# A change to a kernel

A Trainium2 kernel in Tile for eight cores. Each change is traced through the code before it is run; then its result is given, and at the end why.

## The inputs

From the reference program:

~~~python
kernel_name = 'mk_conv_preact_d1_conv_nchw128_1e71f8'
~~~

The reference program's inputs, by name, type and shape, before any split over the cores:

~~~text
x: bfloat16 [1, 128, 224, 224]
L0_conv_b_rel_table: bfloat16 [169, 4]
L0_conv_b_qkv_w: bfloat16 [384, 128]
L0_conv_b_proj_w: bfloat16 [128, 128]
L0_conv_b_proj_b: bfloat16 [128]
L0_conv_b_ln_g: bfloat16 [128]
L0_conv_b_ln_b: bfloat16 [128]
L0_conv_b_fc1_w: bfloat16 [512, 128]
L0_conv_b_fc1_b: bfloat16 [512]
L0_conv_b_fc2_w: bfloat16 [128, 512]
L0_conv_b_fc2_b: bfloat16 [128]
L0_conv_g_rel_table: bfloat16 [3969, 4]
L0_conv_g_qkv_w: bfloat16 [384, 128]
L0_conv_g_proj_w: bfloat16 [128, 128]
L0_conv_g_proj_b: bfloat16 [128]
L0_conv_g_ln_g: bfloat16 [128]
L0_conv_g_ln_b: bfloat16 [128]
L0_conv_g_fc1_w: bfloat16 [512, 128]
L0_conv_g_fc1_b: bfloat16 [512]
L0_conv_g_fc2_w: bfloat16 [128, 512]
L0_conv_g_fc2_b: bfloat16 [128]
~~~

## The kernel

This version passes the check below. Parts that the changes do not touch are left out, as marked.

~~~python
import numpy as np
import concourse.bass as bass
from concourse import mybir
BF = mybir.dt.bfloat16
F32 = mybir.dt.float32
AF = mybir.ActivationFunctionType
OP = mybir.AluOpType
ET = mybir.EngineType
ALL = [list(range(8))]
SQ = float(np.sqrt(32.0))
NF = 6272
SH = 25.0
LIM = 60.0
def input_shard_spec():
    return {}
def kernel(tc, ins, outs):
    nc = tc.nc
    act, vec, pool, pe, sp = nc.scalar, nc.vector, nc.gpsimd, nc.tensor, nc.sync
    pid = nc.partition_id()
    act.preload_act_table_set("natural_log_exp_and_others")
    W = {k[8:]: v for k, v in ins.items() if k != "x"}
    xf = ins["x"][:, :, :, :].rearrange("o c h w -> (o c) (h w)")
    xu = xf.rearrange("p (c u) -> p c u", u=392)
    of = outs[0][:, :, :, :].rearrange("o c h w -> (o c) (h w)")
# ... lines 25 to 33 left out
    blk[113:] = 0.0
    dlt = np.zeros((128, 49))
    for p in range(49):
        dlt[p, p] = dlt[64 + p, p] = -1.0
    aug = np.zeros((128, 1))
    aug[32] = aug[64] = 1.0
    cdat = np.concatenate([eye, eye - 1.0 / 128, np.tile(np.eye(32)[::-1], (4, 1)), np.ones((128, 32)),
                           np.full((128, 1), 1.0 / 128), np.zeros((128, 31)), flip, blk, dlt, -eye, aug, np.kron(np.eye(4), np.eye(32)[::-1]), np.kron(np.eye(2), np.ones((64, 64)))], 1)
# ... lines 42 to 48 stand in the diff
    R1 = nc.dram_tensor("R1", [8, 128, 128 * 28], BF)
    open_pools = []
    def enter(cm):
        open_pools.append(cm)
        return cm.__enter__()
    cst = enter(tc.tile_pool(name="cst", bufs=1))
    S_pool = enter(tc.tile_pool(name="S", bufs=2, space=bass.MemoryType.PSUM))
    A_pool = enter(tc.tile_pool(name="A", bufs=2, space=bass.MemoryType.PSUM))
    M_pool = enter(tc.tile_pool(name="M", bufs=2, space=bass.MemoryType.PSUM))
    def mt():
        return M_pool.tile([128, 512], F32, name="mt")
    def at():
        return A_pool.tile([128, 512], F32, name="at")
    def st():
        return S_pool.tile([128, 2, 512], F32, name="st")
    cb = cst.tile([128, 1042], BF, name="cb")
    gr = cst.tile([128, 128], F32, name="gr")
    ident, cmat, i4, ones = cb[:, 0:128], cb[:, 128:256], cb[:, 256:288], cb[:, 288:320]
    inv = cb[:, 320:321]
    flp = cb[:, 352:480]
# ... lines 69 to 106 stand in the diff
        act.dma_start(out=pw[:], in_=W[pf + "_proj_w"][:, :])
        f1 = wp.tile([128, 4, 128], BF, name="f1" + pf)
        act.dma_start(out=f1[:], in_=W[pf + "_fc1_w"][:, :].rearrange("(j e) i -> e j i", j=4))
        f2 = wp.tile([128, 512], BF, name="f2" + pf)
        act.dma_start(out=f2[:], in_=W[pf + "_fc2_w"][:, :])
        v = wp.tile([128, 4], BF, name="v" + pf)
        for i, n in enumerate(["_proj_b", "_ln_g", "_ln_b", "_fc2_b"]):
# ... lines 114 to 119 stand in the diff
        pe.matmul(ps[:, 384:512], pw[:], cmat, start=True, stop=True)
        w4 = cst.tile([128, 4, 128], BF, name="w4" + pf)
        vec.tensor_copy(w4[:], ps[:].rearrange("p (j f) -> p j f", j=4))
        r["q"], r["k"], r["v"], r["p"] = (w4[:, j, :] for j in range(4))
        ps = mt()
        for j in range(4):
            pe.matmul(ps[:, j * 128:(j + 1) * 128], f2[:, j * 128:(j + 1) * 128], ident, start=True, stop=True)
        w2t = wp.tile([128, 4, 128], BF, name="w2t" + pf)
        vec.tensor_copy(w2t[:], ps[:].rearrange("p (j f) -> p j f", j=4))
        ps = mt()
# ... lines 130 to 142 left out
        vec.tensor_scalar(out=tf[:, 1, :], in0=tf[:, 0, :], scalar1=gf[:, 1:2], scalar2=None, op0=OP.mult)
# ... lines 144 to 148 left out
        on = wp.tile([128, 128], BF, name="on" + pf)
# ... lines 150 to 153 left out
            vec.tensor_scalar(out=bc[:, i, :], in0=on[:], scalar1=s, scalar2=None, op0=OP.mult)
        pc = ps[:, 256:384]
        pe.matmul(pc, bc[:, 0, :], nhl[:, 0, :], start=True, stop=False)
        pe.matmul(pc, bc[:, 0, :], nhl[:, 1, :], start=False, stop=False)
        for j in range(4):
            pe.matmul(pc, bc[:, 2 + j, :], w2t[:, j, :], start=False, stop=False)
        pe.matmul(pc, bc[:, 1, :], ident, start=False, stop=True)
        cr = cst.tile([128, 128], F32, name="cr" + pf)
# ... lines 162 to 379 stand in the diff
            return cm.__enter__()
        p2 = enter2(tc.tile_pool(name="p2", bufs=1))
        kvp = enter2(tc.tile_pool(name="kvp", bufs=4))
        kv1 = enter2(tc.tile_pool(name="kv1", bufs=2))
# ... lines 384 to 391 stand in the diff
            Wq2 = p2.tile([128, 35, 32], BF, name="Wq2")
            Wf = rp.tile([128, 63 * 32], BF, name="Wf", bufs=1)
            for h in range(4):
                sp.dma_start(out=Wf[32 * h:32 * h + 32, :].rearrange("p (u j) -> p u j", j=32), in_=bass.AP(Ts[:].tensor, h * 3969, [[1, 32], [63, 63], [1, 32]]))
            vec.tensor_copy(Wk[:].rearrange("p u j -> p (u j)"), Wf[:, bass.ds(half * 512, 1504)])
            vec.tensor_copy(Wk2[:].rearrange("p u j -> p (u j)"), Wf[:, bass.ds(pid * 128, 1120)])
            Wg = rp.tile([128, 63 * 32], BF, name="Wg", bufs=1)
# ... lines 399 to 406 stand in the diff
                        yflat[:, bass.ds(arow * 112 + half * 3584, 3584)].rearrange("p (r b j) -> p r j b", r=16, b=7))
        Y0 = p2.tile([128, 7, 1024], BF, name="Y0")
        for r in range(2):
            vec.tensor_copy(Y0[:].rearrange("p b (r j) -> p r b j", r=32)[:, 16 * r:16 * r + 16],
                            yflat[:, bass.ds(arow * 112 + 3584 * r, 3584)].rearrange("p (r b j) -> p r b j", r=16, b=7))
        xr1 = zo1 = p2.tile([128, 128, 28], BF, name="zo1")
        sp.dma_start(out=xr1[:], in_=xu[:, :, bass.ds(pid * 28, 28)])
        pool.tensor_tensor(out=xr1[:], in0=xr1[:], in1=wg["c"][:].unsqueeze(2).to_broadcast([128, 128, 28]), op=OP.add)
# ... lines 415 to 435 left out
        def g_v(src, vt):
            for t in range(2):
# ... lines 438 to 441 left out
                dst, sr = vt[:, t * 4:t * 4 + 4, :], ps[:].rearrange("p (j f) -> p j f", j=4)
# ... lines 443 to 451 left out
        def g_sq(kt):
            sq = rp.tile([128, 2, 1024], BF, name="ksq", bufs=1)
# ... lines 454 to 456 left out
        def g_rep(kt, sq, rep):
# ... lines 458 to 476 left out
            src = r1
            for n, dst in ((256, sq[:, :, 512:768]), (128, rep)):
# ... lines 479 to 486 left out
                src = dst
        def g_shift(kt, rep, qa, n, qt, proj, wq):
# ... lines 489 to 491 left out
            for qb in range(0, nb, 1 if exact else 2):
                if exact:
                    mx = rp.tile([128, 4, 2], F32, name="mx2")
                    for h in range(4):
                        hp, hh = h // 2, h % 2
# ... lines 497 to 548 left out
        def rowkv(a):
            yt = ytp.tile([128, 20, 8, 49], BF, name="Yt")
# ... lines 551 to 573 left out
            with tc.collective(replica_groups=ALL, shared_outs=[KV[a][:, :, :]], sems=1) as cc:
                (s0,) = cc.sems
                cc.remote_dma_broadcast_einops(KV[a][:, :, :], kv[:], remote_sem=s0, repeat="R p f -> S R p f")
                cc.wait_inc(s0, 16, acquire=[KV[a][:, :, :]])
# ... lines 578 to 605 left out
            yc = rp.tile([128, 512], BF, name="yc")
            act.activation(yc[:, :n], ps[:, :n], AF.Identity, bias=wg["cb"][:])
            sq = rp.tile([128, 512], BF, name="sq")
# ... lines 609 to 614 left out
            rs = rp.tile([128, 8], F32, name="rs")
# ... lines 616 to 624 left out
        def tail1():
            for c in range(7):
                def emit(j, pz, rs, c=c):
                    u = c * 4 + j
                    vec.scalar_tensor_tensor(out=zo1[:, :, u], in0=pz, scalar=rs, in1=xr1[:, :, u], op0=OP.mult, op1=OP.add)
                yield from g_tail(O2[:, c * 512:(c + 1) * 512], Yq1[:, c * 512:(c + 1) * 512], 512, emit)
            with tc.collective(replica_groups=ALL, shared_outs=[R1[:, :, :]], sems=1) as cc:
                (s0,) = cc.sems
                cc.remote_dma_broadcast_einops(R1[:, :, :], zo1[:].rearrange("p c u -> p (c u)"), remote_sem=s0, repeat="R p f -> S R p f")
                cc.wait_inc(s0, 16, acquire=[R1[:, :, :]])
# ... lines 635 to 650 left out
        def tail2(a):
# ... lines 652 to 654 left out
                def emit(j, pz, rs, c0=c0):
                    u = c0 // 128 + j
                    vec.scalar_tensor_tensor(out=zo[:, :, u], in0=pz, scalar=rs, in1=d["xr"][:, :, u], op0=OP.mult, op1=OP.add)
# ... lines 658 to 660 left out
            with tc.collective(replica_groups=ALL, shared_outs=[land], sems=1) as cc:
                (s0,) = cc.sems
                cc.remote_dma_broadcast_einops(land, zf, remote_sem=s0, repeat="R p f -> S p R f" if a == 2 else "R p f -> S R p f")
                cc.wait_inc(s0, 16, acquire=[land])
# ... lines 665 to 675 left out
        def emit_S(g, hp):
# ... lines 677 to 693 left out
            P = pp.tile([128, 2, 512], BF, name="P2")
# ... lines 695 to 699 left out
        def emit_AV(g):
            ph, b, k = groups[g]
            Ps = [state.pop((g, 0)), state.pop((g, 1))]
            if ph == 0:
                if k == 0:
                    state["av"] = (at(), at())
                av, sm = state["av"]
# ... lines 707 to 711 left out
                if k == 7:
                    lr = rp.tile([128, 512], F32, name="lr", bufs=1)
# ... lines 714 to 716 left out
                    rr = rp.tile([128, 512], BF, name="rr")
# ... lines 718 to 720 left out
            else:
# ... lines 722 to 726 left out
                av = state["av"]
                vt = wins2[b][1]
                for j in range(4):
                    kb = 4 * k + 3 - j
                    for isum in range(2):
                        for h in range(4):
                            pe.matmul(av[32 * h:32 * h + 32, isum * 128:isum * 128 + 128], ones if isum else vt[:, kb, 32 * h:32 * h + 32],
                                      Ps[h // 2][:, h % 2, j * 128:(j + 1) * 128], start=(k == 0 and j == 0 and isum == 0), stop=(k == 1 and j == 3 and isum == 1),
                                      tile_position=(0, 32 * h))
                if k == 1:
                    lr = rp.tile([128, 512], F32, name="lr", bufs=1)
# ... lines 738 to 740 left out
                    rr = rp.tile([128, 512], BF, name="rr")
# ... lines 742 to 744 left out
        jobs = []
# ... lines 746 to 757 left out
        def slot(g, left):
            act_j = sorted((j for j in jobs if j[0] <= g), key=lambda j: j[1])
            cum = 0
            rate = 0
            for j in act_j:
                cum += j[2]
                n = max((j[1] - g - 1) * 3 + left, 1)
                rate = max(rate, -(-cum // n))
            for _ in range(rate):
                live = [j for j in act_j if j[2] > 0]
                if not live:
                    break
                j = next((x for x in live if lock and x is lock[0]), live[0])
                cur[0] = j
                j[2] -= 1
                try:
                    next(j[3])
                except StopIteration:
                    j[2] = 0
                if j[2] == 0:
                    for _ in j[3]:
                        pass
                    jobs.remove(j)
        NG = len(groups)
        with tc.manual_schedule(engines={ET.PE, ET.Activation, ET.DVE}):
# ... lines 783 to 802 left out
            if not exact:
                vec.tensor_reduce(out=fm[:, 0:1], in_=flg[:], op=OP.max, axis=mybir.AxisListType.X)
                with tc.collective(replica_groups=ALL, shared_outs=[fa[:]], sems=1) as cc:
                    (s0,) = cc.sems
                    cc.remote_dma_broadcast_einops(fa[:], fm[:], remote_sem=s0, repeat="R p f -> S p R f")
                    cc.wait_inc(s0, 16, acquire=[fa[:]])
            for _ in tail2(2):
                pass
            for _ in out2(1):
                pass
        for cm in reversed(pools2):
            cm.__exit__(None, None, None)
    fm = cst.tile([128, 4], F32, name="fm")
    vec.memset(fm[:], 0.0)
    fa = cst.tile([128, 8, 4], F32, name="fa")
# ... lines 818 to 832 stand in the diff
~~~

## The check

Each version is built for the chip and then run in the instruction-level simulator with its race detector on. The run must end, and the outputs must be finite and agree with the reference within bounds. A version can fail by a data race, a semaphore race, a deadlock, NaN or inf, wrong values, a read of memory that it has not written, or a refusal by the build. The simulator fills memory that was never written with NaN and refuses most reads of bytes that still belong to an earlier tile. Tile gives a tile its slot at its first write; tiles of one tag take their slots in the order in which the code first writes them, while other ready work may be reordered; a deadlock over slots is found when the kernel is built. The race detector takes semaphore waits and drains, with what follows from them, as order. Queue order serves between TensorE's matmuls and transposes, except in the row-tile case below; on another engine it does not order a compute instruction's write after an earlier compute instruction's read, whatever the distance. It also counts as data races, when nothing orders them, two engines on one PSUM bank and 32-partition quadrant, reads included; two matmuls from different row tiles of one tiling mode into one bank and quadrant; and two Pool instructions in which different Q7 cores both read or both write the same 16 partitions, the cores being counted from each operand's start partition. A wait on an engine's compute instruction covers its earlier compute instructions. Most reads of SBUF or PSUM bytes last written under another tensor's name are refused, padding included.

## Change 1, to the kernel above

~~~diff
--- before.py
+++ after.py
@@ -42,7 +42,6 @@
     c_bf = nc.inline_tensor(cdat.astype(ml_dtypes.bfloat16), name="c_bf")
     c_gr = nc.inline_tensor(grp, name="c_gr")
     Ts = nc.dram_tensor("Ts", [4 * 63 * 63], BF)
-    YT = nc.dram_tensor("YT", [128, 7840], BF)
     G2 = [nc.dram_tensor(f"G2_{a}", [8, 128, 980], BF) for a in range(3)]
     KV = [nc.dram_tensor(f"KV_{a}", [8, 128, 3328], BF) for a in range(3)]
     R2 = [nc.dram_tensor(f"R2_{a}", [8, 128, 896], BF) for a in range(2)]
@@ -69,38 +68,13 @@
     flp4, blk64 = cb[:, 786:914], cb[:, 914:1042]
     blk2, dl49, nident = cb[:, 480:608], cb[:, 608:657], cb[:, 657:785]
     ytp = enter(tc.tile_pool(name="ytp", bufs=1))
-    y1c = tc.tile_pool(name="y1p", bufs=1)
-    y1p = y1c.__enter__()
-    Y1 = y1p.tile([128, 128, 49], BF, name="Y1")
-    s1 = tc.tile_pool(name="s1", bufs=1)
-    s1c = s1
-    s1 = s1.__enter__()
-    s1r = tc.tile_pool(name="s1r", bufs=3)
-    s1rc = s1r
-    s1r = s1r.__enter__()
-    xo = s1.tile([128, NF], BF, name="xo")
-    for p in range(4):
-        sp.dma_start(out=xo[:, p * 1568:(p + 1) * 1568], in_=xf[:, bass.ds(pid * NF + p * 1568, 1568)])
+    wplc = tc.tile_pool(name="wpl", bufs=1)
+    wpl = wplc.__enter__()
     act.dma_start(out=cb[:], in_=c_bf[:, :])
     act.dma_start(out=gr[:], in_=c_gr[:, :])
-    nch = 16
-    stt = s1.tile([128, nch, vec.BN_STATS_DIM], F32, name="stt")
-    for i in range(nch):
-        vec.bn_stats(stt[:, i, :], xo[:, i * 392:(i + 1) * 392])
-    mv = s1.tile([128, 2], F32, name="mv")
-    vec.bn_aggr(mv[:], stt[:])
-    mine = s1.tile([128, 2], F32, name="mine")
-    vec.tensor_copy(mine[:, 0:1], mv[:, 0:1])
-    vec.scalar_tensor_tensor(out=mine[:, 1:2], in0=mv[:, 0:1], scalar=mv[:, 0:1], in1=mv[:, 1:2], op0=OP.mult, op1=OP.add)
-    every = s1.tile([128, 8, 2], F32, name="every")
-    with tc.collective(replica_groups=ALL, shared_outs=[every[:]], sems=1) as cc:
-        (rs,) = cc.sems
-        cc.remote_dma_broadcast_einops(every[:], mine[:], remote_sem=rs, repeat="R p f -> S p R f")
-        cc.wait_inc(rs, 16, acquire=[every[:]])
     eps5 = cst.tile([128, 1], F32, name="eps5")
     vec.memset(eps5[:], 1e-5)
-    def prep(pf, wp):
-        r = {}
+    def load_w(pf, wp):
         wn = wp.tile([128, 3, 128], BF, name="wn" + pf)
         act.dma_start(out=wn[:], in_=W[pf + "_qkv_w"][:, :].rearrange("(j o) i -> o j i", j=3))
         pw = wp.tile([128, 128], BF, name="pw" + pf)
@@ -114,6 +88,9 @@
             act.dma_start(out=v[:, i:i + 1], in_=W[pf + n][:].rearrange("(p o) -> p o", o=1))
         b1 = wp.tile([128, 4], BF, name="b1" + pf)
         act.dma_start(out=b1[:], in_=W[pf + "_fc1_b"][:].rearrange("(j p) -> p j", j=4))
+        return wn, pw, f1, f2, v, b1
+    def prep(pf, wp, wn, pw, f1, f2, v, b1):
+        r = {}
         ps = mt()
         for j in range(3):
             pe.matmul(ps[:, j * 128:(j + 1) * 128], wn[:, j, :], ident, start=True, stop=True)
@@ -162,218 +139,371 @@
         vec.tensor_copy(cr[:], pc)
         r["c"] = cr
         return r
-    wb = prep("b", s1)
+    gs = cst.tile([128, 6], F32, name="gs")
     tb = W["b_rel_table"][:, :].tensor
-    braw = s1.tile([128, 49, 4], BF, name="braw")
-    vec.memset(braw[:], 0.0)
-    for w in range(2):
-        for i1 in range(7):
-            src = bass.AP(tb, i1 * 52, [[52, 7], [4, 7], [1, 28]])
-            pool.dma_start(out=braw[64 * w:64 * w + 49, 7 * i1:7 * i1 + 7, :].rearrange("p a h -> p (a h)"), in_=src)
-    B1 = s1.tile([128, 4, 8, 49], BF, name="B1")
-    B1t = s1.tile([128, 4, 8, 49], BF, name="B1t")
-    for i in range(8):
-        pool.tensor_copy(B1[:, :, i, :], braw[:].rearrange("p q h -> p h q"))
-        pool.tensor_copy(B1t[:, :, i, :], braw[:, ::-1, :].rearrange("p q h -> p h q"))
-    ps = mt()
-    pe.matmul(ps[:, 0:16], gr[:], every[:].rearrange("p r f -> p (r f)"), start=True, stop=True)
-    gs = s1.tile([128, 6], F32, name="gs")
-    vec.tensor_reduce(out=gs[:, 0:2], in_=ps[:, 0:16].rearrange("p (r f) -> p f r", f=2), op=OP.add, axis=mybir.AxisListType.X)
-    vec.tensor_mul(gs[:, 2:3], gs[:, 0:1], gs[:, 0:1])
-    vec.tensor_sub(gs[:, 2:3], gs[:, 1:2], gs[:, 2:3])
-    act.activation(gs[:, 3:4], gs[:, 2:3], AF.Ln, bias=eps5[:])
-    act.activation(gs[:, 4:5], gs[:, 3:4], AF.Exp, scale=-0.5)
-    vec.scalar_tensor_tensor(out=gs[:, 5:6], in0=gs[:, 0:1], scalar=-1.0, in1=gs[:, 4:5], op0=OP.mult, op1=OP.mult)
-    xn = s1.tile([128, NF + 512], BF, name="xn")
-    pool.memset(xn[:, NF:], 0.0)
-    for p in range(4):
-        src = xo[:, p * 1568:(p + 1) * 1568].rearrange("c (i q j) -> c i j q", i=7, q=32)
-        dst = xn[:, p * 1568:(p + 1) * 1568].rearrange("c (i j q) -> c i j q", i=7, j=7)
-        if p == 1 or p == 3:
-            act.activation(dst, src, AF.Identity, bias=gs[:, 5:6], scale=gs[:, 4:5])
-        else:
-            vec.tensor_scalar(out=dst, in0=src, scalar1=gs[:, 4:5], scalar2=gs[:, 5:6], op0=OP.mult, op1=OP.add)
-    qT = s1.tile([128, NF + 512], BF, name="qT")
-    pool.memset(qT[:, NF:], 0.0)
-    kT = s1.tile([128, NF + 512], BF, name="kT")
-    pool.memset(kT[:, NF:], 0.0)
-    V1 = s1.tile([128, 64, 128], BF, name="V1")
-    chunks = [(i * 512, min(512, NF - i * 512)) for i in range(13)]
-    for c0, n in chunks:
-        ps = mt()
-        pe.matmul(ps[:, :n], wb["q"], xn[:, c0:c0 + n], start=True, stop=True)
-        vec.tensor_scalar(out=qT[:, c0:c0 + n], in0=ps[:, :n], scalar1=SQ, scalar2=None, op0=OP.mult)
-        ps = mt()
-        pe.matmul(ps[:, :n], wb["k"], xn[:, c0:c0 + n], start=True, stop=True)
-        act.copy(kT[:, c0:c0 + n], ps[:, :n])
-    for g in range(16):
-        ps = mt()
-        for j in range(4):
-            for w in range(2):
-                pr = g * 4 + j
-                p, q = pr // 16, 2 * (pr % 16) + w
-                b0 = p * 1568 + q
-                pe.matmul(ps[64 * w:64 * w + 64, j * 128:(j + 1) * 128], xn[:, b0:b0 + 32 * 63 + 1:32], wb["v"], start=True, stop=True,
-                          tile_position=(0, 64 * w))
-        dst = V1[:, g * 4:g * 4 + 4, :]
-        src = ps[:].rearrange("p (j f) -> p j f", j=4)
-        if g % 2:
-            act.copy(dst, src)
-        else:
-            vec.tensor_copy(dst, src)
-    wg = prep("g", s1)
-    wa = {}
-    for nm in "qk":
-        t = cst.tile([128, 2, 128], BF, name="wa" + nm)
-        pool.memset(t[:], 0.0)
-        v = wg[nm].rearrange("p (a b) -> p a b", a=2)
-        vec.tensor_scalar(out=t[:, :, 0:32], in0=v[:, :, 0:32], scalar1=SQ if nm == "q" else 1.0, scalar2=None, op0=OP.mult)
-        vec.tensor_scalar(out=t[:, :, 96:128], in0=v[:, :, 32:64], scalar1=SQ if nm == "q" else 1.0, scalar2=None, op0=OP.mult)
-        wa[nm] = t
-    one32 = cst.tile([128, 1], F32, name="one32")
-    vec.tensor_copy(one32[:], cb[:, 785:786])
-    tiny = cst.tile([128, 1], F32, name="tiny")
-    vec.memset(tiny[:], 1e-37)
     half = pid % 2
     arow = pid // 2
-    tn = s1.tile([63, 63, 4], BF, name="tn")
-    act.dma_start(out=tn[:], in_=W["g_rel_table"][:, :].rearrange("(u v) h -> u v h", u=63))
-    tt = s1.tile([63, 4, 63], BF, name="tt")
-    pool.tensor_copy(tt[:], tn[:].rearrange("u v h -> u h v"))
-    act.dma_start(out=Ts[:].rearrange("(h u v) -> u h v", h=4, u=63), in_=tt[:])
-    bm = s1.tile([63, 2], F32, name="bm")
-    vec.tensor_reduce(out=bm[:, 0:1], in_=tt[:].rearrange("u h v -> u (h v)"), op=OP.max, axis=mybir.AxisListType.X)
-    vec.tensor_reduce(out=bm[:, 1:2], in_=tt[:].rearrange("u h v -> u (h v)"), op=OP.min, axis=mybir.AxisListType.X)
-    bmb = s1.tile([63, 2, 128], BF, name="bmb")
-    pb = mt()
+    wb, wg, wa, raww = {}, {}, {}, {}
+    one32 = cst.tile([128, 1], F32, name="one32")
+    tiny = cst.tile([128, 1], F32, name="tiny")
+    flg = cst.tile([128, 48], F32, name="flg")
+    nbm = cst.tile([128, 1], F32, name="nbm")
     bex = cst.tile([128, 2], F32, name="bex")
-    for i, op in ((0, OP.max), (1, OP.min)):
-        vec.tensor_scalar(out=bmb[:, i, :], in0=ones[0:63, 0:1].to_broadcast([63, 128]), scalar1=bm[:, i:i + 1], scalar2=None, op0=OP.mult)
-        pe.matmul(pb[:, 64 * i:64 * i + 63], bmb[:, i, :], ident[0:63, 0:63], start=True, stop=True)
-        vec.tensor_reduce(out=bex[:, i:i + 1], in_=pb[:, 64 * i:64 * i + 63], op=op, axis=mybir.AxisListType.X)
-    flg = cst.tile([128, 32], F32, name="flg")
-    vec.memset(flg[:], 0.0)
-    vec.tensor_sub(flg[:, 31:32], bex[:, 0:1], bex[:, 1:2])
-    nbm = cst.tile([128, 1], F32, name="nbm")
-    vec.tensor_scalar(out=nbm[:], in0=bex[:, 0:1], scalar1=-1.0, scalar2=None, op0=OP.mult)
     EB = [cst.tile([128, 4, 44, 32], BF, name="E1"), cst.tile([128, 4, 32, 32], BF, name="E2")]
-    for h in range(4):
-        raw = s1r.tile([128, 60, 32], BF, name="ebraw", bufs=1)
-        for r2 in range(4):
-            sp.dma_start(out=raw[32 * r2:32 * r2 + 32, :, :], in_=bass.AP(Ts[:].tensor, h * 3969 + (3 - r2) * 63, [[1, 32], [63, 60], [1, 32]]))
-        e = s1r.tile([128, 1920], BF, name="ebf", bufs=1)
-        for c0 in range(0, 1920, 480):
+    tn = wpl.tile([63, 63, 4], BF, name="tn")
+    def load_weights():
+        for pf in "bg":
+            raww[pf] = load_w(pf, wpl)
+        act.dma_start(out=tn[:], in_=W["g_rel_table"][:, :].rearrange("(u v) h -> u v h", u=63))
+    def setup_weights():
+        wb.update(prep("b", wpl, *raww["b"]))
+        wg.update(prep("g", wpl, *raww["g"]))
+        for nm in "qk":
+            t = cst.tile([128, 2, 128], BF, name="wa" + nm)
+            pool.memset(t[:], 0.0)
+            v = wg[nm].rearrange("p (a b) -> p a b", a=2)
+            vec.tensor_scalar(out=t[:, :, 0:32], in0=v[:, :, 0:32], scalar1=SQ if nm == "q" else 1.0, scalar2=None, op0=OP.mult)
+            vec.tensor_scalar(out=t[:, :, 96:128], in0=v[:, :, 32:64], scalar1=SQ if nm == "q" else 1.0, scalar2=None, op0=OP.mult)
+            wa[nm] = t
+        vec.tensor_copy(one32[:], cb[:, 785:786])
+        vec.memset(tiny[:], 1e-37)
+        tt = wpl.tile([63, 4, 63], BF, name="tt")
+        pool.tensor_copy(tt[:], tn[:].rearrange("u v h -> u h v"))
+        act.dma_start(out=Ts[:].rearrange("(h u v) -> u h v", h=4, u=63), in_=tt[:])
+        bm = wpl.tile([63, 2], F32, name="bm")
+        vec.tensor_reduce(out=bm[:, 0:1], in_=tt[:].rearrange("u h v -> u (h v)"), op=OP.max, axis=mybir.AxisListType.X)
+        vec.tensor_reduce(out=bm[:, 1:2], in_=tt[:].rearrange("u h v -> u (h v)"), op=OP.min, axis=mybir.AxisListType.X)
+        bmb = wpl.tile([63, 2, 128], BF, name="bmb")
+        pb = mt()
+        for i, op in ((0, OP.max), (1, OP.min)):
+            vec.tensor_scalar(out=bmb[:, i, :], in0=ones[0:63, 0:1].to_broadcast([63, 128]), scalar1=bm[:, i:i + 1], scalar2=None, op0=OP.mult)
+            pe.matmul(pb[:, 64 * i:64 * i + 63], bmb[:, i, :], ident[0:63, 0:63], start=True, stop=True)
+            vec.tensor_reduce(out=bex[:, i:i + 1], in_=pb[:, 64 * i:64 * i + 63], op=op, axis=mybir.AxisListType.X)
+        vec.memset(flg[:], 0.0)
+        vec.tensor_sub(flg[:, 31:32], bex[:, 0:1], bex[:, 1:2])
+        vec.tensor_scalar(out=nbm[:], in0=bex[:, 0:1], scalar1=-1.0, scalar2=None, op0=OP.mult)
+    def stage1(exact):
+        y1c = tc.tile_pool(name="y1p", bufs=1)
+        y1p = y1c.__enter__()
+        Y1 = y1p.tile([128, 128, 49], BF, name="Y1")
+        s1c = tc.tile_pool(name="s1", bufs=1)
+        s1 = s1c.__enter__()
+        s1rc = tc.tile_pool(name="s1r", bufs=3)
+        s1r = s1rc.__enter__()
+        xo = s1.tile([128, NF], BF, name="xo")
+        for p in range(4):
+            sp.dma_start(out=xo[:, p * 1568:(p + 1) * 1568], in_=xf[:, bass.ds(pid * NF + p * 1568, 1568)])
+        if not exact:
+            load_weights()
+            stt = s1.tile([128, 16, vec.BN_STATS_DIM], F32, name="stt")
+            for i in range(16):
+                vec.bn_stats(stt[:, i, :], xo[:, i * 392:(i + 1) * 392])
+            mv = s1.tile([128, 2], F32, name="mv")
+            vec.bn_aggr(mv[:], stt[:])
+            mine = s1.tile([128, 2], F32, name="mine")
+            vec.tensor_copy(mine[:, 0:1], mv[:, 0:1])
+            vec.scalar_tensor_tensor(out=mine[:, 1:2], in0=mv[:, 0:1], scalar=mv[:, 0:1], in1=mv[:, 1:2], op0=OP.mult, op1=OP.add)
+            every = s1.tile([128, 8, 2], F32, name="every")
+            with tc.collective(replica_groups=ALL, shared_outs=[every[:]], sems=1) as cc:
+                (rs,) = cc.sems
+                cc.remote_dma_broadcast_einops(every[:], mine[:], remote_sem=rs, repeat="R p f -> S p R f")
+                cc.wait_inc(rs, 16, acquire=[every[:]])
+            setup_weights()
             ps = mt()
-            pe.matmul(ps[:, :480], flp4, raw[:].rearrange("p u j -> p (u j)")[:, c0:c0 + 480], start=True, stop=True)
-            act.activation(e[:, c0:c0 + 480], ps[:, :480], AF.Exp, bias=nbm[:])
-        vec.tensor_copy(EB[0][:, h, :, :].rearrange("p u j -> p (u j)"), e[:, bass.ds(half * 512, 1408)])
-        vec.tensor_copy(EB[1][:, h, :, :].rearrange("p u j -> p (u j)"), e[:, bass.ds(pid * 128, 1024)])
-    O1 = s1.tile([128, NF], BF, name="O1")
-    for p in range(4):
-        for hr in range(2):
-            av = [at(), at()]
-            sm = [mt(), mt()]
-            dm = []
-            for hp in range(2):
+            pe.matmul(ps[:, 0:16], gr[:], every[:].rearrange("p r f -> p (r f)"), start=True, stop=True)
+            vec.tensor_reduce(out=gs[:, 0:2], in_=ps[:, 0:16].rearrange("p (r f) -> p f r", f=2), op=OP.add, axis=mybir.AxisListType.X)
+            vec.tensor_mul(gs[:, 2:3], gs[:, 0:1], gs[:, 0:1])
+            vec.tensor_sub(gs[:, 2:3], gs[:, 1:2], gs[:, 2:3])
+            act.activation(gs[:, 3:4], gs[:, 2:3], AF.Ln, bias=eps5[:])
+            act.activation(gs[:, 4:5], gs[:, 3:4], AF.Exp, scale=-0.5)
+            vec.scalar_tensor_tensor(out=gs[:, 5:6], in0=gs[:, 0:1], scalar=-1.0, in1=gs[:, 4:5], op0=OP.mult, op1=OP.mult)
+        xn = s1.tile([128, NF + 512], BF, name="xn")
+        pool.memset(xn[:, NF:], 0.0)
+        for p in range(4):
+            src = xo[:, p * 1568:(p + 1) * 1568].rearrange("c (i q j) -> c i j q", i=7, q=32)
+            dst = xn[:, p * 1568:(p + 1) * 1568].rearrange("c (i j q) -> c i j q", i=7, j=7)
+            if p == 1 or p == 3:
+                act.activation(dst, src, AF.Identity, bias=gs[:, 5:6], scale=gs[:, 4:5])
+            else:
+                vec.tensor_scalar(out=dst, in0=src, scalar1=gs[:, 4:5], scalar2=gs[:, 5:6], op0=OP.mult, op1=OP.add)
+        qT = s1.tile([128, NF + 512], BF, name="qT")
+        pool.memset(qT[:, NF:], 0.0)
+        kT = s1.tile([128, NF + 512], BF, name="kT")
+        pool.memset(kT[:, NF:], 0.0)
+        V1 = s1.tile([128, 64, 128], BF, name="V1")
+        O1 = s1.tile([128, NF], BF, name="O1")
+        chunks = [(i * 512, min(512, NF - i * 512)) for i in range(13)]
+        def qk(c):
+            c0, n = chunks[c]
+            ps = mt()
+            pe.matmul(ps[:, :n], wb["q"], xn[:, c0:c0 + n], start=True, stop=True)
+            vec.tensor_scalar(out=qT[:, c0:c0 + n], in0=ps[:, :n], scalar1=SQ, scalar2=None, op0=OP.mult)
+            ps = mt()
+            pe.matmul(ps[:, :n], wb["k"], xn[:, c0:c0 + n], start=True, stop=True)
+            act.copy(kT[:, c0:c0 + n], ps[:, :n])
+            yield
+        def vg(g):
+            ps = mt()
+            for j in range(4):
+                for w in range(2):
+                    pr = g * 4 + j
+                    b0 = pr // 16 * 1568 + 2 * (pr % 16) + w
+                    pe.matmul(ps[64 * w:64 * w + 64, j * 128:(j + 1) * 128], xn[:, b0:b0 + 32 * 63 + 1:32], wb["v"], start=True, stop=True,
+                              tile_position=(0, 64 * w))
+            dst = V1[:, g * 4:g * 4 + 4, :]
+            src = ps[:].rearrange("p (j f) -> p j f", j=4)
+            if g % 2:
+                act.copy(dst, src)
+            else:
+                vec.tensor_copy(dst, src)
+            yield
+        def tail(c):
+            c0, n = chunks[c]
+            nj = n // 128
+            ps = mt()
+            pe.matmul(ps[:, :n], wb["p"], O1[:, c0:c0 + n], start=True, stop=False)
+            pe.matmul(ps[:, :n], cmat, xn[:, c0:c0 + n], start=False, stop=True)
+            yc = s1r.tile([128, 512], BF, name="yc")
+            act.activation(yc[:, :n], ps[:, :n], AF.Identity, bias=wb["cb"][:])
+            sq = s1r.tile([128, 512], BF, name="sq")
+            (vec if c > 8 else pool).tensor_mul(sq[:, :n], yc[:, :n], yc[:, :n])
+            yield
+            pv = mt()
+            for j in range(nj):
+                pe.matmul(pv[:, j:j + 1], sq[:, j * 128:(j + 1) * 128], inv, start=True, stop=True)
+            rs = s1r.tile([128, 8], F32, name="rs")
+            act.activation(rs[:, 0:nj], pv[:, 0:nj], AF.Ln, bias=eps5[:])
+            act.activation(rs[:, 4:4 + nj], rs[:, 0:nj], AF.Exp, scale=-0.5)
+            yield
+            pz = mt()
+            for j in range(nj):
+                for t in range(2):
+                    pe.matmul(pz[:, j * 128:(j + 1) * 128], yc[:, j * 128:(j + 1) * 128], wb["m"][:, t, :], start=(t == 0), stop=(t == 1))
+            for j in range(nj):
+                vec.scalar_tensor_tensor(out=Y1[:, :, c0 // 128 + j], in0=pz[:, j * 128:(j + 1) * 128], scalar=rs[:, 4 + j:5 + j], in1=wb["c"][:], op0=OP.mult, op1=OP.add)
+            yield
+        braw = s1.tile([128, 49, 4], BF, name="braw")
+        vec.memset(braw[:], 0.0)
+        for w in range(2):
+            for i1 in range(7):
+                src = bass.AP(tb, i1 * 52, [[52, 7], [4, 7], [1, 28]])
+                pool.dma_start(out=braw[64 * w:64 * w + 49, 7 * i1:7 * i1 + 7, :].rearrange("p a h -> p (a h)"), in_=src)
+        if exact:
+            B1 = s1.tile([128, 4, 8, 49], BF, name="B1")
+            B1t = s1.tile([128, 4, 8, 49], BF, name="B1t")
+            for i in range(8):
+                pool.tensor_copy(B1[:, :, i, :], braw[:].rearrange("p q h -> p h q"))
+                pool.tensor_copy(B1t[:, :, i, :], braw[:, ::-1, :].rearrange("p q h -> p h q"))
+            for f, n in ((qk, 13), (vg, 16)):
+                for c in range(n):
+                    for _ in f(c):
+                        pass
+            for p in range(4):
+                for hr in range(2):
+                    av = [at(), at()]
+                    sm = [mt(), mt()]
+                    dm = []
+                    for hp in range(2):
+                        S = st()
+                        for hh in range(2):
+                            pe.matmul(S[:, hh, 0:392], ident, B1t[:, 2 * hp + hh, :, :].rearrange("p i t -> p (i t)"), start=True, stop=False)
+                        for i in range(8):
+                            for w in range(2):
+                                b0 = p * 1568 + 16 * hr + 2 * i + w
+                                for hh in range(2):
+                                    h = 2 * hp + hh
+                                    pe.matmul(S[64 * w:64 * w + 64, hh, i * 49:(i + 1) * 49], qT[32 * h:32 * h + 32, b0:b0 + 32 * 63 + 1:32],
+                                              kT[32 * h:32 * h + 32, b0:b0 + 32 * 48 + 1:32], start=False, stop=(i == 7), tile_position=(32 * h, 64 * w))
+                        mx = s1r.tile([128, 16], BF, name="mx1")
+                        vec.tensor_reduce(out=mx[:].rearrange("p (a i) -> p a i", a=2), in_=S[:, :, 0:392].rearrange("p a (i t) -> p a i t", t=49), op=OP.max, axis=mybir.AxisListType.X)
+                        d = s1r.tile([128, 16, 49], BF, name="dm1")
+                        vec.tensor_tensor(out=d[:], in0=mx[:].unsqueeze(2).to_broadcast([128, 16, 49]), in1=dl49.unsqueeze(1).to_broadcast([128, 16, 49]), op=OP.mult)
+                        dm.append(d)
+                    for hp in range(2):
+                        S = st()
+                        for hh in range(2):
+                            pe.matmul(S[:, hh, 0:392], blk2, dm[hp][:, 8 * hh:8 * hh + 8, :].rearrange("p i t -> p (i t)"), start=True, stop=False)
+                            pe.matmul(S[:, hh, 0:392], flp, B1[:, 2 * hp + hh, :, :].rearrange("p i t -> p (i t)"), start=False, stop=False)
+                        for i in range(8):
+                            for w in range(2):
+                                b0 = p * 1568 + 16 * hr + 2 * i + w
+                                for hh in range(2):
+                                    h = 2 * hp + hh
+                                    sl = slice(b0, b0 + 32 * 48 + 1, 32)
+                                    pe.matmul(S[64 * w:64 * w + 64, hh, i * 49:(i + 1) * 49], kT[32 * h:32 * h + 32, b0:b0 + 32 * 63 + 1:32], qT[32 * h:32 * h + 32, sl],
+                                              start=False, stop=(i == 7), tile_position=(32 * h, 64 * w))
+                        P = s1r.tile([128, 2, 392], BF, name="P1")
+                        act.activation(P[:], S[:, :, 0:392], AF.Exp)
+                        for i in range(8):
+                            for w in range(2):
+                                for hh in range(2):
+                                    h = 2 * hp + hh
+                                    pe.matmul(av[w][32 * h:32 * h + 32, i * 49:(i + 1) * 49], V1[64 * w:64 * w + 49, p * 16 + hr * 8 + i, 32 * h:32 * h + 32],
+                                              P[64 * w:64 * w + 49, hh, i * 49:(i + 1) * 49], start=True, stop=True, tile_position=(64 * w, 32 * h))
+                        for w in range(2):
+                            for hh in range(2):
+                                h = 2 * hp + hh
+                                pe.matmul(sm[w][32 * h:32 * h + 32, 0:392], ones[64 * w:64 * w + 49, :], P[64 * w:64 * w + 49, hh, :], start=True, stop=True,
+                                          tile_position=(64 * w, 32 * h))
+                    for w in range(2):
+                        lr = s1r.tile([128, 392], F32, name="lr")
+                        act.activation(lr[:], sm[w][:, 0:392], AF.Ln)
+                        rr = s1r.tile([128, 392], F32, name="rr")
+                        act.activation(rr[:], lr[:], AF.Exp, scale=-1.0)
+                        dst = O1[:, p * 1568:(p + 1) * 1568].rearrange("c (t q) -> c t q", q=32)[:, :, 16 * hr + w:16 * hr + 16:2].rearrange("c t i -> c i t")
+                        vec.tensor_tensor(out=dst, in0=av[w][:, 0:392].rearrange("c (i t) -> c i t", i=8),
+                                          in1=rr[:].rearrange("c (i t) -> c i t", i=8), op=OP.mult)
+            for c in range(13):
+                for _ in tail(c):
+                    pass
+        else:
+            bt = s1.tile([128, 676], BF, name="bt")
+            pool.dma_start(out=bt[:], in_=bass.AP(tb, 0, [[0, 128], [1, 676]]))
+            bx = s1.tile([128, 2], F32, name="bx")
+            vec.tensor_reduce(out=bx[:, 0:1], in_=bt[:], op=OP.max, axis=mybir.AxisListType.X)
+            vec.tensor_reduce(out=bx[:, 1:2], in_=bt[:], op=OP.min, axis=mybir.AxisListType.X)
+            vec.tensor_sub(flg[:, 32:33], bx[:, 0:1], bx[:, 1:2])
+            nb1 = s1.tile([128, 1], F32, name="nb1")
+            vec.tensor_scalar(out=nb1[:], in0=bx[:, 0:1], scalar1=-1.0, scalar2=None, op0=OP.mult)
+            ps = mt()
+            pe.matmul(ps[:, 0:196], flp, braw[:].rearrange("p q h -> p (q h)"), start=True, stop=True)
+            Eb = s1.tile([128, 4, 8, 49], BF, name="Eb")
+            es = s1.tile([128, 196], BF, name="es")
+            act.activation(es[:], ps[:, 0:196], AF.Exp, bias=nb1[:])
+            for i in range(8):
+                pool.tensor_copy(Eb[:, :, i, :], es[:].rearrange("p (q h) -> p h q", h=4))
+            acc = s1.tile([128, 392], F32, name="acc")
+            pool.memset(acc[:], 0.0)
+            def etab(h):
+                raw = s1r.tile([128, 60, 32], BF, name="ebraw", bufs=2)
+                for r2 in range(4):
+                    sp.dma_start(out=raw[32 * r2:32 * r2 + 32, :, :], in_=bass.AP(Ts[:].tensor, h * 3969 + (3 - r2) * 63, [[1, 32], [63, 60], [1, 32]]))
+                yield
+                e = s1r.tile([128, 1920], BF, name="ebf", bufs=1)
+                for c0 in range(0, 1920, 480):
+                    ps = mt()
+                    pe.matmul(ps[:, :480], flp4, raw[:].rearrange("p u j -> p (u j)")[:, c0:c0 + 480], start=True, stop=True)
+                    act.activation(e[:, c0:c0 + 480], ps[:, :480], AF.Exp, bias=nbm[:])
+                    yield
+                vec.tensor_copy(EB[0][:, h, :, :].rearrange("p u j -> p (u j)"), e[:, bass.ds(half * 512, 1408)])
+                vec.tensor_copy(EB[1][:, h, :, :].rearrange("p u j -> p (u j)"), e[:, bass.ds(pid * 128, 1024)])
+                yield
+            Pst = {}
+            def sc(n):
+                p, hr, hp = n // 4, n // 2 % 2, n % 2
                 S = st()
-                for hh in range(2):
-                    pe.matmul(S[:, hh, 0:392], ident, B1t[:, 2 * hp + hh, :, :].rearrange("p i t -> p (i t)"), start=True, stop=False)
                 for i in range(8):
                     for w in range(2):
                         b0 = p * 1568 + 16 * hr + 2 * i + w
                         for hh in range(2):
                             h = 2 * hp + hh
-                            pe.matmul(S[64 * w:64 * w + 64, hh, i * 49:(i + 1) * 49], qT[32 * h:32 * h + 32, b0:b0 + 32 * 63 + 1:32],
-                                      kT[32 * h:32 * h + 32, b0:b0 + 32 * 48 + 1:32], start=False, stop=(i == 7), tile_position=(32 * h, 64 * w))
-                mx = s1r.tile([128, 16], BF, name="mx1")
-                vec.tensor_reduce(out=mx[:].rearrange("p (a i) -> p a i", a=2), in_=S[:, :, 0:392].rearrange("p a (i t) -> p a i t", t=49), op=OP.max, axis=mybir.AxisListType.X)
-                d = s1r.tile([128, 16, 49], BF, name="dm1")
-                vec.tensor_tensor(out=d[:], in0=mx[:].unsqueeze(2).to_broadcast([128, 16, 49]), in1=dl49.unsqueeze(1).to_broadcast([128, 16, 49]), op=OP.mult)
-                dm.append(d)
-            for hp in range(2):
-                S = st()
-                for hh in range(2):
-                    pe.matmul(S[:, hh, 0:392], blk2, dm[hp][:, 8 * hh:8 * hh + 8, :].rearrange("p i t -> p (i t)"), start=True, stop=False)
-                    pe.matmul(S[:, hh, 0:392], flp, B1[:, 2 * hp + hh, :, :].rearrange("p i t -> p (i t)"), start=False, stop=False)
-                for i in range(8):
+                            pe.matmul(S[64 * w:64 * w + 64, hh, i * 49:(i + 1) * 49], kT[32 * h:32 * h + 32, b0:b0 + 32 * 63 + 1:32],
+                                      qT[32 * h:32 * h + 32, b0:b0 + 32 * 48 + 1:32], start=True, stop=True, tile_position=(32 * h, 64 * w))
+                P = s1r.tile([128, 2, 392], BF, name="P1", bufs=5)
+                act.activation(P[:], S[:, :, 0:392], AF.Exp, bias=-SH)
+                vec.tensor_mul(P[:].rearrange("p a f -> p (a f)"), P[:].rearrange("p a f -> p (a f)"), Eb[:, 2 * hp:2 * hp + 2, :, :].rearrange("p a i q -> p (a i q)"))
+                Pst[n] = P
+            def avn(n):
+                p, q4 = n // 4, n % 4
+                Ps = [Pst[n // 2 * 2], Pst[n // 2 * 2 + 1]]
+                X = [at(), at()]
+                for i in range(4):
                     for w in range(2):
-                        b0 = p * 1568 + 16 * hr + 2 * i + w
-                        for hh in range(2):
-                            h = 2 * hp + hh
-                            sl = slice(b0, b0 + 32 * 48 + 1, 32)
-                            pe.matmul(S[64 * w:64 * w + 64, hh, i * 49:(i + 1) * 49], kT[32 * h:32 * h + 32, b0:b0 + 32 * 63 + 1:32], qT[32 * h:32 * h + 32, sl],
-                                      start=False, stop=(i == 7), tile_position=(32 * h, 64 * w))
-                P = s1r.tile([128, 2, 392], BF, name="P1")
-                act.activation(P[:], S[:, :, 0:392], AF.Exp)
-                for i in range(8):
-                    for w in range(2):
-                        for hh in range(2):
-                            h = 2 * hp + hh
-                            pe.matmul(av[w][32 * h:32 * h + 32, i * 49:(i + 1) * 49], V1[64 * w:64 * w + 49, p * 16 + hr * 8 + i, 32 * h:32 * h + 32],
-                                      P[64 * w:64 * w + 49, hh, i * 49:(i + 1) * 49], start=True, stop=True, tile_position=(64 * w, 32 * h))
+                        for h in range(4):
+                            o = (n % 2 * 4 + i) * 49
+                            pe.matmul(X[w][32 * h:32 * h + 32, i * 49:(i + 1) * 49], V1[64 * w:64 * w + 49, p * 16 + q4 * 4 + i, 32 * h:32 * h + 32],
+                                      Ps[h // 2][64 * w:64 * w + 49, h % 2, o:o + 49], start=True, stop=True, tile_position=(64 * w, 32 * h))
                 for w in range(2):
-                    for hh in range(2):
-                        h = 2 * hp + hh
-                        pe.matmul(sm[w][32 * h:32 * h + 32, 0:392], ones[64 * w:64 * w + 49, :], P[64 * w:64 * w + 49, hh, :], start=True, stop=True,
-                                  tile_position=(64 * w, 32 * h))
-            for w in range(2):
-                lr = s1r.tile([128, 392], F32, name="lr")
-                act.activation(lr[:], sm[w][:, 0:392], AF.Ln)
-                rr = s1r.tile([128, 392], F32, name="rr")
+                    for h in range(4):
+                        pe.matmul(X[w][32 * h:32 * h + 32, 196:392], ones[64 * w:64 * w + 49, :], Ps[h // 2][64 * w:64 * w + 49, h % 2, n % 2 * 196:n % 2 * 196 + 196],
+                                  start=True, stop=True, tile_position=(64 * w, 32 * h))
+                lr = s1r.tile([128, 2, 196], F32, name="lr")
+                for w in range(2):
+                    act.activation(lr[:, w, :], X[w][:, 196:392], AF.Ln, bias=tiny[:])
+                rr = s1r.tile([128, 2, 196], BF, name="rr")
                 act.activation(rr[:], lr[:], AF.Exp, scale=-1.0)
-                dst = O1[:, p * 1568:(p + 1) * 1568].rearrange("c (t q) -> c t q", q=32)[:, :, 16 * hr + w:16 * hr + 16:2].rearrange("c t i -> c i t")
-                vec.tensor_tensor(out=dst, in0=av[w][:, 0:392].rearrange("c (i t) -> c i t", i=8),
-                                  in1=rr[:].rearrange("c (i t) -> c i t", i=8), op=OP.mult)
-    def tail(wt, Osl, rsl, n, rp, emit):
-        nj = n // 128
-        ps = mt()
-        pe.matmul(ps[:, :n], wt["p"], Osl, start=True, stop=False)
-        pe.matmul(ps[:, :n], cmat, rsl, start=False, stop=True)
-        yc = rp.tile([128, 512], BF, name="yc")
-        vec.tensor_scalar(out=yc[:, :n], in0=ps[:, :n], scalar1=wt["cb"][:], scalar2=None, op0=OP.add)
-        sq = rp.tile([128, 512], BF, name="sq")
-        vec.tensor_mul(sq[:, :n], yc[:, :n], yc[:, :n])
-        pv = mt()
-        for j in range(nj):
-            pe.matmul(pv[:, j:j + 1], sq[:, j * 128:(j + 1) * 128], inv, start=True, stop=True)
-        rs = rp.tile([128, 8], F32, name="rs")
-        act.activation(rs[:, 0:nj], pv[:, 0:nj], AF.Ln, bias=eps5[:])
-        act.activation(rs[:, 4:4 + nj], rs[:, 0:nj], AF.Exp, scale=-0.5)
-        pz = mt()
-        for j in range(nj):
-            for t in range(2):
-                pe.matmul(pz[:, j * 128:(j + 1) * 128], yc[:, j * 128:(j + 1) * 128], wt["m"][:, t, :], start=(t == 0), stop=(t == 1))
-        for j in range(nj):
-            emit(j, pz[:, j * 128:(j + 1) * 128], rs[:, 4 + j:5 + j])
-    for c0, n in chunks:
-        def emit1(j, pz, rs, c0=c0):
-            vec.scalar_tensor_tensor(out=Y1[:, :, c0 // 128 + j], in0=pz, scalar=rs, in1=wb["c"][:], op0=OP.mult, op1=OP.add)
-        tail(wb, O1[:, c0:c0 + n], xn[:, c0:c0 + n], n, s1r, emit1)
-    s1rc.__exit__(None, None, None)
-    s1c.__exit__(None, None, None)
-    y2c = tc.tile_pool(name="y2p", bufs=1)
-    y2p = y2c.__enter__()
-    Ysend = y2p.tile([128, 8, 20, 49], BF, name="Ysend")
-    for s in range(8):
-        eng = (vec.tensor_copy, pool.tensor_copy, act.copy)[s % 3]
-        eng(Ysend[:, s, :, :], Y1[:, 18 * (s // 2):18 * (s // 2) + 20, :])
-    Yr = y2p.tile([128, 8, 980], BF, name="Yr")
-    Yt = ytp.tile([128, 20, 8, 49], BF, name="Yt")
-    with tc.collective(replica_groups=ALL, shared_outs=[Yr[:]] + [g[:, :, :] for g in G2], sems=4) as cc:
-        sems = cc.sems
-        cc.remote_dma_broadcast_einops(Yr[:], Ysend[:].rearrange("p s c u -> p s (c u)"), remote_sem=sems[0], rearrange="R p S f -> S p R f")
-        for i, cs in enumerate((73, 91, 108)):
-            cc.remote_dma_broadcast_einops(G2[i][:, :, :], Y1[:, cs:cs + 20, :].rearrange("p c u -> p (c u)"), remote_sem=sems[1 + i], repeat="R p f -> S R p f")
-        cc.wait_inc(sems[0], 16, acquire=[Yr[:]])
-        for i in range(3):
-            cc.wait_inc(sems[1 + i], 16, acquire=[G2[i][:, :, :]])
-    for r in range(8):
-        eng = (vec.tensor_copy, pool.tensor_copy, act.copy)[r % 3]
-        eng(Yt[:, :, r, :], Yr[:, r, :].rearrange("p (c u) -> p c u", u=49))
-    sp.dma_start(out=YT[:, :], in_=Yt[:].rearrange("p c r u -> p (c r u)"))
-    y2c.__exit__(None, None, None)
-    y1c.__exit__(None, None, None)
-    def stage2(exact):
+                for w in range(2):
+                    dst = O1[:, p * 1568:(p + 1) * 1568].rearrange("c (t q) -> c t q", q=32)[:, :, 8 * q4 + w:8 * q4 + 8:2].rearrange("c t i -> c i t")
+                    vec.tensor_tensor(out=dst, in0=X[w][:, 0:196].rearrange("c (i t) -> c i t", i=4),
+                                      in1=rr[:, w, :].rearrange("c (i t) -> c i t", i=4), op=OP.mult)
+                lf = lr[:].rearrange("p w q -> p (w q)")
+                t = s1r.tile([128, 392], F32, name="lr4", bufs=2)
+                pool.tensor_mul(t[:], lf, lf)
+                pool.tensor_mul(t[:], t[:], t[:])
+                pool.tensor_tensor(out=acc[:], in0=acc[:], in1=t[:], op=OP.add)
+            jobs = []
+            for c in range(4, 13):
+                jobs.append([0, 4 if c < 8 else 8 if c < 11 else 12, 1, qk(c)])
+            for g in range(16):
+                jobs.append([max(g - 1, 0), g + 1, 1, vg(g)])
+            for c in range(13):
+                b = min(c // 3, 3)
+                jobs.append([4 * b + 6, 4 * b + 10, 3, tail(c)])
+            for h in range(4):
+                jobs.append([0, 8 + 2 * h, 6, etab(h)])
+            def slot(g, left):
+                act_j = sorted((j for j in jobs if j[0] <= g), key=lambda j: j[1])
+                cum = rate = 0
+                for j in act_j:
+                    cum += j[2]
+                    rate = max(rate, -(-cum // max((j[1] - g - 1) * 2 + left, 1)))
+                for _ in range(rate):
+                    live = [j for j in act_j if j[2] > 0]
+                    if not live:
+                        break
+                    j = live[0]
+                    j[2] -= 1
+                    next(j[3], None)
+                    if j[2] == 0:
+                        for _ in j[3]:
+                            pass
+                        jobs.remove(j)
+            with tc.manual_schedule(engines={ET.PE, ET.Activation, ET.DVE}):
+                for c in range(4):
+                    for _ in qk(c):
+                        pass
+                for n in range(16):
+                    sc(n)
+                    slot(n, 2)
+                    if n > 1:
+                        avn(n - 2)
+                    slot(n, 1)
+                avn(14)
+                slot(16, 1)
+                avn(15)
+                live = [j[3] for j in sorted(jobs, key=lambda j: j[1])]
+                run = []
+                while live or run:
+                    if live and len(run) < 3:
+                        run.append(live.pop(0))
+                    run = [j for j in run if next(j, 0) is None]
+                vec.tensor_reduce(out=flg[:, 33:34], in_=acc[:], op=OP.max, axis=mybir.AxisListType.X)
+                vec.tensor_scalar(out=flg[:, 33:34], in0=flg[:, 33:34], scalar1=LIM ** -3, scalar2=None, op0=OP.mult)
+        s1rc.__exit__(None, None, None)
+        s1c.__exit__(None, None, None)
+        y2c = tc.tile_pool(name="y2p", bufs=1)
+        y2p = y2c.__enter__()
+        Ysend = y2p.tile([128, 8, 20, 49], BF, name="Ysend")
+        for s in range(8):
+            eng = (vec.tensor_copy, pool.tensor_copy, act.copy)[s % 3]
+            eng(Ysend[:, s, :, :], Y1[:, 18 * (s // 2):18 * (s // 2) + 20, :])
+        Yr = y2p.tile([128, 8, 980], BF, name="Yr")
+        Yt = ytp.tile([128, 20, 8, 49], BF, name="Yt")
+        with tc.collective(replica_groups=ALL, shared_outs=[Yr[:]] + [g[:, :, :] for g in G2], sems=4) as cc:
+            sems = cc.sems
+            cc.remote_dma_broadcast_einops(Yr[:], Ysend[:].rearrange("p s c u -> p s (c u)"), remote_sem=sems[0], rearrange="R p S f -> S p R f")
+            for i, cs in enumerate((73, 91, 108)):
+                cc.remote_dma_broadcast_einops(G2[i][:, :, :], Y1[:, cs:cs + 20, :].rearrange("p c u -> p (c u)"), remote_sem=sems[1 + i], repeat="R p f -> S R p f")
+            cc.wait_inc(sems[0], 16, acquire=[Yr[:]])
+            for i in range(3):
+                cc.wait_inc(sems[1 + i], 16, acquire=[G2[i][:, :, :]])
+        for r in range(8):
+            eng = (vec.tensor_copy, act.copy)[r in (1, 4)]
+            eng(Yt[:, :, r, :], Yr[:, r, :].rearrange("p (c u) -> p c u", u=49))
+        y2c.__exit__(None, None, None)
+        y1c.__exit__(None, None, None)
+        return Yt
+    def stage2(exact, Yt0):
         pools2 = []
         def enter2(cm):
             pools2.append(cm)
@@ -384,8 +514,6 @@
         pp = enter2(tc.tile_pool(name="pp", bufs=7))
         rp = enter2(tc.tile_pool(name="rp", bufs=2))
         if exact:
-            Yt0 = ytp.tile([128, 20, 8, 49], BF, name="Yt")
-            sp.dma_start(out=Yt0[:].rearrange("p c r u -> p (c r u)"), in_=YT[:, :])
             Wk = p2.tile([128, 47, 32], BF, name="Wk")
             Wk2 = p2.tile([128, 35, 32], BF, name="Wk2")
             Wq = p2.tile([128, 47, 32], BF, name="Wq")
@@ -399,8 +527,6 @@
             pool.tensor_copy(Wg[:], Wf[:, ::-1])
             vec.tensor_copy(Wq[:].rearrange("p u j -> p (u j)"), Wg[:, bass.ds((half * -512) + 512, 1504)])
             vec.tensor_copy(Wq2[:].rearrange("p u j -> p (u j)"), Wg[:, bass.ds((pid * -128) + 896, 1120)])
-        else:
-            Yt0 = Yt
         yflat = Yt0[:].rearrange("p c r u -> p (c r u)")
         Yq1 = p2.tile([128, 3584], BF, name="Yq1")
         vec.tensor_copy(Yq1[:].rearrange("p (r j b) -> p r j b", r=16, j=32),
@@ -818,15 +944,17 @@
     fr = cst.tile([128, 128], BF, name="fr")
     f1 = cst.tile([128, 2], F32, name="f1")
     fi = cst.tile([1, 1], mybir.dt.int32, name="fi")
-    stage2(False)
+    y = stage1(False)
+    wplc.__exit__(None, None, None)
+    stage2(False, y)
     vec.tensor_reduce(out=f1[:, 0:1], in_=fa[:], op=OP.max, axis=mybir.AxisListType.XY)
-    vec.tensor_scalar(out=f1[:, 1:2], in0=f1[:, 0:1], scalar1=LIM, scalar2=None, op0=OP.is_gt)
+    vec.tensor_scalar(out=f1[:, 1:2], in0=f1[:, 0:1], scalar1=LIM, scalar2=None, op0=OP.is_le)
     vec.tensor_scalar(out=fr[:], in0=ones[:, 0:1].to_broadcast([128, 128]), scalar1=f1[:, 1:2], scalar2=None, op0=OP.mult)
     ps = mt()
     pe.matmul(ps[:, 0:1], fr[:], ones[:, 0:1], start=True, stop=True)
-    vec.tensor_copy(fi[:], ps[0:1, 0:1])
+    vec.tensor_scalar(out=fi[:], in0=ps[0:1, 0:1], scalar1=-1.0, scalar2=128.0, op0=OP.mult, op1=OP.add)
     redo = nc.values_load(fi[0:1, 0:1], min_val=0, max_val=128)
     with tc.If(redo > 0):
-        stage2(True)
+        stage2(True, stage1(True))
     for cm in reversed(open_pools):
         cm.__exit__(None, None, None)
~~~

### Trace

**Step 1. The hunks.**
- Hunk 1 drops the DRAM tensor `YT`.
- Hunk 2 drops the top-level stage-1 pools and statistics. It opens `wpl` and splits `prep` into `load_w` and `prep`.
- Hunk 4 widens `flg` to 48 columns and moves `gs` to `cst`. It adds `load_weights`, `setup_weights` and `stage1(exact)`. The exact branch keeps the old two-pass softmax. The other branch uses `exp(S-25)` times a table `Eb`, with jobs under `manual_schedule`. New tags are `bt`, `bx`, `nb1`, `Eb`, `es`, `acc`, `lr4`, and `P1` with five slots.
- Hunks 4 and 5 pass `Yt0` into `stage2` and drop the reload from `YT`.
- Hunk 6 calls `stage1` and `stage2`, flips the flag to `is_le`, and redoes both stages in the If.

**Step 2. Pool nesting and moved names.** `ytp` opens, then `wpl`, then `y1p`, `s1`, `s1r`. The exits run `s1rc`, `s1c`, `y2c`, `y1c`, then `wplc`, which is last-in first-out. Are weights read after `wpl` closes? `w4` and `cr` come from `cst`. `wg["c"]` and `wg["cb"]` were already read in stage 2 after the old `s1` closed, and `wb` comes out of the same `prep`. The pools of "m" and "cb" lie in left-out lines. On the first pass `wpl` is open whenever `wb` is read. `gs` is in `cst`, so the exact call finds it.

**Step 3. Writers of the small tiles.** `vec.memset(flg[:], 0.0)` sits in `setup_weights`, before the writes of columns 31, 32 and 33. `tiny` and `one32` are written there too. `braw` is memset whole, then DMA fills partitions 0..48 and 64..112. The last table element read is 6·52+6·52+6·4+27 = 675, inside 13·13·4 = 676, so `bt` with 676 columns covers the table.

**Step 4. The bias table.** The exact branch adds `flp` times `B1`, where `B1[:, h, i, q]` is `braw[:, q, h]`. The new branch multiplies `flp` by `braw` laid out as (q h), 196 columns, and copies `"p (q h) -> p h q"` into `Eb[:, :, i, :]`. This is the same key-by-query orientation. The shift `nb1` is constant over the table and cancels in the softmax. Rows 49..63 hold exp(0 − max), which is finite, and no AV matmul reads them.

**Step 5. Scores: banks and row tiles.** `S[:, hh, :]` is 512 fp32, one bank. With h = 2hp+hh, bank hh takes only row tile 32h, and w picks partitions 0..63 or 64..127. Do two row tiles meet in one bank and quadrant? Within a tile, no. Across reuse of a slot, the next writes wait for the release, which follows the ACT read. Each matmul has `start=True, stop=True` on its own 49 columns; the Trainium skill's PSUM page says such a start clears bits and not data, so earlier columns remain.

**Step 6. Columns of `kT` before `sc`.** The program order is fixed on PE, ACT and DVE, so a late `qk` would be a read of unwritten bytes.
- n=0 (p=0) reads to column 31+2016 = 2047. Chunks 0..3 end at 2047 and are emitted first.
- n=4 reads to 3615, so chunk 7 is needed; deadline 4.
- n=8 reads to 5183, chunk 10; deadline 8.
- n=12 reads to 6751: chunk 12 ends at 6271 and the memset pad reaches 6783.

Does `slot` keep deadlines? At g = d−1 with left=1 the divisor is max(0·2+1, 1) = 1, so `rate` is at least the whole remaining count of jobs due by d, and `live[0]` takes the earliest first. Chunks 4..7 are therefore out by `slot(3, 1)`.

**Step 7. `avn`.** At n=2 `avn(0)` needs P 0 and 1, both scored, and V1 groups pr 0..3 from `vg(0)`, due by 1. At n=9 `avn(7)` has p=1, q4=3, o from 196, P 6 and 7, and `vg(7)` due by 8. `avn(15)` needs `vg(15)`, released at 14 and due at 16, so done by `slot(15, 1)`. Output columns are q = 8·q4+2i+w, which equals 2·(4·q4+i)+w of `vg`. The layout agrees.

**Step 8. `X` banks.** `X[0]` takes row tile 0 and `X[1]` row tile 64; h selects quadrants. Can ACT and DVE read one bank together? ACT reads 196:392 for both w, then Exp writes `rr`, and the DVE multiply has `in1=rr[:, w, :]`. That dependence orders the two engines. The multiply has one PSUM input only, as the skill's PSUM page demands.

**Step 9. Tails.** `tail(0..2)` read O1 to column 1535, inside p=0, finished by `avn(3)` at n=5; release is 6. `tail(3..5)` reach 3071 < 3136; `avn(7)` runs at n=9, release 10. `tail(6..8)` reach 4607 < 4704; `avn(11)` at n=13, release 14. `tail(9..12)` have release 18 and run only in the final drain, after `avn(15)`.

**Step 10. Slots.** Drain rounds: A1; A2 B1; A3 B2 C1; A ends, B3, C2; then D1. The fourth `yc` comes after A's last matmul, so three slots serve. Each step uses one `mt` and finishes with it. `P1`: at n=5 the live ones are 2..5 plus released 0 and 1; five suffice. `ebraw` 2 and `ebf` 1 serve `etab` run in sequence by deadlines 8, 10, 12, 14; six `next` calls match six yields. A and S pools with M fill 2+4+2 = 8 banks.

**Step 11. Pool work.** `acc` is memset before use. Squares and adds all start at partition 0, so core k meets only its own 16 partitions. No Pool operand is in PSUM. `sq` for c ≤ 8 reads SBUF `yc`.

**Step 12. Space.** Large stage-1 tiles: xo 12544, three of 13568, V1 16384, O1 12544, Y1 12544; rotating about 36 KB; the printed rest of `cst` about 28 KB, `ytp` 15680, `wpl` about 15 KB with unseen parts. That comes near 193 KiB against about 208, with the weights moved rather than added. The total cannot be closed exactly.

**Step 13. Values and the flag.** Could Ln or Exp yield infinity? With `bias=tiny[:]` the log is at least about −85, and exp(85) fits bf16. `acc` sums sixteen fourth powers; at log −21 it is 3.1 million against 60⁴ = 12.96 million. Column 33 carries it divided by 60³. If all pass, count 128 gives −128+128 = 0 and no redo.

**Step 14. `Yt`.** The two collectives' order is kept, and `Yt` is filled by DVE and ACT in full for r 0..7, then passed as `y`. `YT` has no printed reader left. On a redo, `stage1(True)` writes a fresh `Yt`.

**Step 15. Weighing.** No printed line gives a certain failure. The riskiest new access is the read of `kT`, `V1` and `O1` by interleaved jobs; the divisor `max((j[1] - g - 1) * 2 + left, 1)` closes it, with the releases of step 9. Residual risks are SBUF space and the redo path's unseen lines. The forecast is a pass.

Verdict before the run: it passes the check (chance of passing: 77 in 100).

### Result

The version passed the check.

## Why change 1 passed

A near version deadlocked:

~~~text
concourse.bass_interp.DeadlockException: Deadlock detected!
Tile yc_2397 (needed by I-2398, InstActivation from kernel.py::267) is waiting for a slot of tag 'yc' (without tag= or offset=, a tile's tag is its name) of pool 's1r' (bufs=3); all of that tag's slots are held by yc_2376, yc_2383, yc_2390.
Tile mt_2408 (needed by I-2409, InstMatmult from kernel.py::273) is waiting for a slot of tag 'mt' (without tag= or offset=, a tile's tag is its name) of pool 'M' (bufs=2); all of that tag's slots are held by mt_2394, mt_2401.
If the tiles on a line above must be live at the same time, raise bufs= for their tag or give some of them another tag.
[cut]
~~~

From that version to this one (the hunks that bear on the fault; 3 others are left out):

~~~diff
--- before.py
+++ after.py
@@ -468,11 +466,16 @@
                     sc(n)
                     slot(n, 2)
-                    if n:
-                        avn(n - 1)
+                    if n > 1:
+                        avn(n - 2)
                     slot(n, 1)
+                avn(14)
+                slot(16, 1)
                 avn(15)
                 live = [j[3] for j in sorted(jobs, key=lambda j: j[1])]
-                while live:
-                    live = [j for j in live if next(j, 0) is None]
+                run = []
+                while live or run:
+                    if live and len(run) < 3:
+                        run.append(live.pop(0))
+                    run = [j for j in run if next(j, 0) is None]
                 vec.tensor_reduce(out=flg[:, 33:34], in_=acc[:], op=OP.max, axis=mybir.AxisListType.X)
                 vec.tensor_scalar(out=flg[:, 33:34], in0=flg[:, 33:34], scalar1=LIM ** -3, scalar2=None, op0=OP.mult)
~~~

The easiest place to break is the final drain, since `tail(9..12)` have release 18 and all run there. Each tail takes a `yc` in its first step and reads it last in its third, in the `pz` matmuls; `yc` has three slots. Inside `tc.manual_schedule` the PE, ACT and DVE work keeps its written order.

The near version stepped every remaining job per round with `while live:`, so at least four first steps in a row were written before the third step of any of those tails. The message shows it: `yc_2397` waits while `yc_2376`, `yc_2383` and `yc_2390` hold all three slots. Likely `mt_2394` is the fourth tail's `ps`, held because its activation into `yc_2397` cannot run, and `mt_2401`, seven numbers on like each `yc` from the one before, is the `ps` of a fifth first step, whose activation stands behind that one. The matmul needing `mt_2408`, at line 273 a `pv` one and so in a second step, then stops PE before the third steps that would free a `yc`.

The rule comes from the check's slot statement and the message: a slot wait must not depend on work written later on a stopped engine. `if live and len(run) < 3:` keeps it. The fourth tail starts only in the round after the first has run dry, so its `yc` is written after the first tail's `pz` matmuls. Nothing of the near version could reach a chip.

The trace in hindsight. The forecast was right. Step 10 decided it, by writing the drain rounds out against three `yc` slots.

Step 1 is false: "Hunk 6 calls `stage1`" is the seventh of seven hunks, and "New tags are" includes `P1`, which the old code already had. Step 6 is false: "n=0 (p=0) reads to column 31+2016 = 2047"; with hr=0 it is 15+2016 = 2031. Likewise n=4 reads to 3599, not 3615, n=8 to 5167, not 5183, n=12 to 6735, not 6751; the printed figures belong to hr=1. The chunks named still hold. Step 10 is false in "Drain rounds: A1; A2 B1": by the rates of `slot`, `slot(16, 1)` leaves `tail(8)` with only its first step written, so the drain opens on that tail's second step and `tail(9)` joins in the next round; the bound of three `yc` slots still holds.

The build settles space, which step 12 left open. Steps 2, 4 and 12 leaned on left-out lines. Which runs took the redo arm is not shown.

To carry over. When jobs written as generators are interleaved under a fixed engine order, write out the rounds of the final drain and check that the jobs holding a tile across steps never exceed that tag's slots.
